# Rework of the reciprocal-denominator round trip through DRAM, and a later slot for the decay computation

A Trainium2 kernel in raw Bass, reviewed for correctness before it was run.

## The reference

~~~python
import numpy as np
import jax
import jax.numpy as jnp
def _softmax(x, axis=-1):
    return jax.nn.softmax(x, axis=axis)
def _gelu(x):
    return jax.nn.gelu(x, approximate=True)
def _silu(x):
    return jax.nn.silu(x)
def _sigmoid(x):
    return jax.nn.sigmoid(x)
def _layernorm(x, axis=-1, eps=1e-05):
    m = jnp.mean(x, axis=axis, keepdims=True)
    v = jnp.var(x, axis=axis, keepdims=True)
    return (x - m) / jnp.sqrt(v + eps)
def _scatter_add(tgt, idx, src, axis=0):
    return tgt.at[idx].add(src)
def _segment_sum(src, seg, n):
    return jax.ops.segment_sum(src, seg, n)
kernel_name = 'mk_prb_d1_jaxref_r8_d4958e'
def setup_inputs(seed: int=0):
    np.random.seed(seed)
    _w = jnp.asarray
    def _L0_attn_setup():
        import jax, jax.numpy as jnp
        import numpy as np
        H = 16
        EPS_DEN = 1e-06
        def _decay_scan(x, decay, init):
            xT = jnp.moveaxis(x, 2, 0)
            def step(s, xt):
                s = decay * s + xt
                return (s, s)
            _, ys = jax.lax.scan(step, init, xT)
            return jnp.moveaxis(ys, 0, 2)
        def _phi(z):
            return jax.nn.elu(z) + 1.0
        def _reference_tuple_inner(x, w_qkv, w_out, decay_param):
            B, T, Hid = x.shape
            D = Hid // H
            qkv = x @ w_qkv
            q, k, v = jnp.split(qkv, 3, axis=-1)
            def to_bhtd(t):
                return t.reshape(B, T, H, D).transpose(0, 2, 1, 3)
            q = _phi(to_bhtd(q))
            k = _phi(to_bhtd(k))
            v = to_bhtd(v)
            decay = jax.nn.sigmoid(decay_param).reshape(1, H, 1)
            init = jnp.zeros((B, H, D), dtype=x.dtype)
            running_kv = _decay_scan(k * v, decay, init)
            running_ksum = _decay_scan(k, decay, init)
            den = jnp.clip(jnp.sum(q * running_ksum, axis=-1, keepdims=True), EPS_DEN, None)
            out = q * running_kv / den
            out = out.transpose(0, 2, 1, 3).reshape(B, T, Hid) @ w_out
            new_kv = running_kv[:, :, -1, :]
            new_ksum = running_ksum[:, :, -1, :]
            return (out, new_kv, new_ksum)
        key = jax.random.key(seed)
        k1, k2, k3 = jax.random.split(key, 3)
        x = jax.random.normal(k1, (2, 512, 256), dtype=jnp.float32)
        w_qkv = jax.random.normal(k2, (256, 768), dtype=jnp.float32) * 0.02
        w_out = jax.random.normal(k3, (256, 256), dtype=jnp.float32) * 0.02
        decay_param = jnp.full((H,), 0.95, dtype=jnp.float32)
        return {'x': x, 'w_qkv': w_qkv, 'w_out': w_out, 'decay_param': decay_param}
    _L0_attn_in = _L0_attn_setup()
    def _L0_ffn_setup():
        import jax, jax.numpy as jnp
        import numpy as np
        B, S, D, F, E, K = (2, 256, 256, 512, 8, 1)
        def _silu_mul(gu):
            g, u = jnp.split(gu, 2, axis=-1)
            return jax.nn.silu(g) * u
        def _moe_forward(hidden_states, router_w, w_gate_up, w_down, shared_gate_up, shared_down, top_k=K):
            b, s, d = hidden_states.shape
            x = hidden_states.reshape(-1, d)
            router_logits = x @ router_w.T
            topk_vals, topk_ids = jax.lax.top_k(router_logits, top_k)
            gate = jax.nn.sigmoid(topk_vals.astype(jnp.float32)).astype(x.dtype)
            xs = (x[:, None, :] * gate[:, :, None]).reshape(-1, d)
            ids_flat = topk_ids.reshape(-1)
            n_experts = w_gate_up.shape[0]
            def body(acc, inp):
                wg, wd, e = inp
                h = _silu_mul(xs @ wg)
                o = h @ wd
                mask = (ids_flat == e)[:, None]
                return (acc + jnp.where(mask, o, jnp.zeros((), o.dtype)), None)
            acc0 = jnp.zeros_like(xs)
            routed, _ = jax.lax.scan(body, acc0, (w_gate_up, w_down, jnp.arange(n_experts)))
            routed = routed.reshape(-1, top_k, d).sum(1)
            shared = _silu_mul(x @ shared_gate_up) @ shared_down
            return (routed + shared).reshape(b, s, d)
        key = jax.random.key(seed)
        ks = jax.random.split(key, 6)
        scale = 0.02
        return {'hidden_states': jax.random.normal(ks[0], (B, S, D), jnp.float32), 'router_w': jax.random.normal(ks[1], (E, D), jnp.float32) * scale, 'w_gate_up': jax.random.normal(ks[2], (E, D, 2 * F), jnp.float32) * scale, 'w_down': jax.random.normal(ks[3], (E, F, D), jnp.float32) * scale, 'shared_gate_up': jax.random.normal(ks[4], (D, 2 * F), jnp.float32) * scale, 'shared_down': jax.random.normal(ks[5], (F, D), jnp.float32) * scale}
    _L0_ffn_in = _L0_ffn_setup()
    _d = {'L0_attn_x': _L0_attn_in['x'], 'L0_attn_w_qkv': _L0_attn_in['w_qkv'], 'L0_attn_w_out': _L0_attn_in['w_out'], 'L0_attn_decay_param': _L0_attn_in['decay_param'], 'L0_ffn_router_w': _L0_ffn_in['router_w'], 'L0_ffn_w_gate_up': _L0_ffn_in['w_gate_up'], 'L0_ffn_w_down': _L0_ffn_in['w_down'], 'L0_ffn_shared_gate_up': _L0_ffn_in['shared_gate_up'], 'L0_ffn_shared_down': _L0_ffn_in['shared_down']}
    _x0 = _d['L0_attn_x']
    _d['L0_attn_x'] = jax.random.normal(jax.random.fold_in(jax.random.key(seed), 1), (1, 1024, 256), dtype=_x0.dtype)
    del _x0
    return _d
def reference(L0_attn_x, L0_attn_w_qkv, L0_attn_w_out, L0_attn_decay_param, L0_ffn_router_w, L0_ffn_w_gate_up, L0_ffn_w_down, L0_ffn_shared_gate_up, L0_ffn_shared_down):
    def _L0_attn_ref(x, w_qkv, w_out, decay_param):
        import jax, jax.numpy as jnp
        import numpy as np
        H = 16
        EPS_DEN = 1e-06
        def _decay_scan(x, decay, init):
            xT = jnp.moveaxis(x, 2, 0)
            def step(s, xt):
                s = decay * s + xt
                return (s, s)
            _, ys = jax.lax.scan(step, init, xT)
            return jnp.moveaxis(ys, 0, 2)
        def _phi(z):
            return jax.nn.elu(z) + 1.0
        def _reference_tuple_inner(x, w_qkv, w_out, decay_param):
            B, T, Hid = x.shape
            D = Hid // H
            qkv = x @ w_qkv
            q, k, v = jnp.split(qkv, 3, axis=-1)
            def to_bhtd(t):
                return t.reshape(B, T, H, D).transpose(0, 2, 1, 3)
            q = _phi(to_bhtd(q))
            k = _phi(to_bhtd(k))
            v = to_bhtd(v)
            decay = jax.nn.sigmoid(decay_param).reshape(1, H, 1)
            init = jnp.zeros((B, H, D), dtype=x.dtype)
            running_kv = _decay_scan(k * v, decay, init)
            running_ksum = _decay_scan(k, decay, init)
            den = jnp.clip(jnp.sum(q * running_ksum, axis=-1, keepdims=True), EPS_DEN, None)
            out = q * running_kv / den
            out = out.transpose(0, 2, 1, 3).reshape(B, T, Hid) @ w_out
            new_kv = running_kv[:, :, -1, :]
            new_ksum = running_ksum[:, :, -1, :]
            return (out, new_kv, new_ksum)
        return _reference_tuple_inner(x, w_qkv, w_out, decay_param)[0]
    def _L0_ffn_ref(hidden_states, router_w, w_gate_up, w_down, shared_gate_up, shared_down):
        import jax, jax.numpy as jnp
        import numpy as np
        B, S, D, F, E, K = (2, 256, 256, 512, 8, 1)
        def _silu_mul(gu):
            g, u = jnp.split(gu, 2, axis=-1)
            return jax.nn.silu(g) * u
        def _moe_forward(hidden_states, router_w, w_gate_up, w_down, shared_gate_up, shared_down, top_k=K):
            b, s, d = hidden_states.shape
            x = hidden_states.reshape(-1, d)
            router_logits = x @ router_w.T
            topk_vals, topk_ids = jax.lax.top_k(router_logits, top_k)
            gate = jax.nn.sigmoid(topk_vals.astype(jnp.float32)).astype(x.dtype)
            xs = (x[:, None, :] * gate[:, :, None]).reshape(-1, d)
            ids_flat = topk_ids.reshape(-1)
            n_experts = w_gate_up.shape[0]
            def body(acc, inp):
                wg, wd, e = inp
                h = _silu_mul(xs @ wg)
                o = h @ wd
                mask = (ids_flat == e)[:, None]
                return (acc + jnp.where(mask, o, jnp.zeros((), o.dtype)), None)
            acc0 = jnp.zeros_like(xs)
            routed, _ = jax.lax.scan(body, acc0, (w_gate_up, w_down, jnp.arange(n_experts)))
            routed = routed.reshape(-1, top_k, d).sum(1)
            shared = _silu_mul(x @ shared_gate_up) @ shared_down
            return (routed + shared).reshape(b, s, d)
        return _moe_forward(hidden_states, router_w, w_gate_up, w_down, shared_gate_up, shared_down)
    x = L0_attn_x
    xn = _layernorm(x, axis=-1)
    x = x + _L0_attn_ref(xn, L0_attn_w_qkv, L0_attn_w_out, L0_attn_decay_param) + _L0_ffn_ref(xn, L0_ffn_router_w, L0_ffn_w_gate_up, L0_ffn_w_down, L0_ffn_shared_gate_up, L0_ffn_shared_down)
    return x
_drawn_inputs = setup_inputs
def setup_inputs(seed=0):
    import zlib
    import numpy as np
    out = dict(_drawn_inputs(seed))
    spreads = {'L0_attn_decay_param': (0.949999988079071, 0.6)}
    factors = {'L0_attn_w_qkv': 23.297,
     'L0_attn_w_out': 23.071,
     'L0_ffn_router_w': 6.562,
     'L0_ffn_w_gate_up': 6.115,
     'L0_ffn_w_down': 6.098,
     'L0_ffn_shared_gate_up': 8.0,
     'L0_ffn_shared_down': 8.0}
    for name, (base, spread) in spreads.items():
        noise = np.random.default_rng([zlib.crc32(name.encode()), seed]).standard_normal(out[name].shape)
        drawn = base * np.exp(spread * noise) if base else spread * noise
        out[name] = jnp.asarray(drawn.astype(out[name].dtype))
    for name, factor in factors.items():
        out[name] = (out[name] * factor).astype(out[name].dtype)
    return out
~~~

## The kernel before

This version passed the check below.

Parts that the change does not touch are left out, as marked.

~~~python
from contextlib import ExitStack
import concourse.bass as bass
from concourse import mybir
ALU = mybir.AluOpType
ACT = mybir.ActivationFunctionType
AX = mybir.AxisListType
F32 = mybir.dt.float32
F32R = mybir.dt.float32r
BF16 = mybir.dt.bfloat16
I32 = mybir.dt.int32
P = 128
HEADS = 16
EPS_LN = 1e-5
EPS_DEN = 1e-6
SLOTS = 144
HS = SLOTS // 2
WARM = 14
def build(nc, x, w_qkv, w_out, decay_param, router_w, w_gate_up, w_down, shared_gate_up, shared_down, out):
    _, T, D = x.shape
    E, _, F2 = w_gate_up.shape
    F = F2 // 2
    NT = T // P
    KC = D // P
    FC = F // P
    NH = T // 512
    TH = NT // NH
    HC = HEADS // KC
    HD = D // HEADS
    TILES = (T + E * (SLOTS - 1)) // SLOTS
    STEPS = (T - 1) // SLOTS
    ROWS = (TILES + 3) * SLOTS
    x_rows = x.rearrange("a (i p) d -> p (a i) d", p=P)
    out_rows = out.rearrange("a (i p) d -> p (a i) d", p=P)
    sorted_rows = nc.dram_tensor("sorted_rows", (ROWS, D), F32, kind="Internal").ap()
    rden_rows = nc.dram_tensor("rden_rows", (HEADS, T), F32, kind="Internal").ap()
    den_rows = nc.dram_tensor("den_rows", (NT * HEADS, P), F32, kind="Internal").ap()
    with ExitStack() as ctx:
        def sb(name, shape, dt):
            return ctx.enter_context(nc.sbuf_tensor(name, shape, dt))
        def sem(name):
            return ctx.enter_context(nc.semaphore(name))
        ident = sb("ident", [P, P], F32)
        before = sb("before", [P, P], BF16)
        ones = sb("ones", [P, P], BF16)
        nothing = sb("nothing", [P, P], BF16)
        eps = sb("eps", [P, 1], F32)
        root_eps = sb("root_eps", [P, 1], F32)
        exp_eps = sb("exp_eps", [P, 1], F32)
        head_of = sb("head_of", [P, KC, HEADS], F32)
        head_r = sb("head_r", [P, KC, HEADS], F32R)
        spread = sb("spread", [HEADS, KC, P], F32)
        em = sb("em", [P, E], F32)
        em_int = sb("em_int", [P, E], I32)
        steps_int = sb("steps_int", [P, E, STEPS + 1], I32)
        steps = sb("steps", [P, E, STEPS + 1], F32)
        restart = sb("restart", [P, E, NT], F32)
        ones8 = sb("ones8", [P, E], F32)
        ZK = 16
        ZW = ROWS * D // P // ZK
        zeros = sb("zeros", [P, ZW], F32)
        x_sb = sb("x_sb", [P, NT, D], F32)
        xn = sb("xn", [P, NT, D], F32)
        bn = sb("bn", [P, NT, 6], F32)
        mv = sb("mv", [P, NT, 2], F32)
        ve = sb("ve", [P, NT], F32)
        sd = sb("sd", [P, NT], F32)
# ... lines 67 to 71 left out
        xT_lo = sb("xT_lo", [P, KC, T], F32R)
        router = sb("router", [E, D], F32)
        rT = sb("rT", [P, KC, 2, E], F32R)
        logits = sb("logits", [P, E, NT], F32)
# ... lines 76 to 95 left out
        wout = sb("wout", [P, KC, D], F32)
        dec_h = sb("dec_h", [HEADS, 1], F32)
        dec_in = sb("dec_in", [HEADS, 1], F32)
        dec_e = sb("dec_e", [HEADS, 1], F32)
        dec_1 = sb("dec_1", [HEADS, 1], F32)
        decay = sb("decay", [P, KC], F32)
        ez = sb("ez", [P, 2, 512], F32)
        rz = sb("rz", [P, 2, 512], F32)
# ... lines 104 to 140 left out
        ps = ctx.enter_context(nc.psum_tensor("ps", [P, 8, 512], F32))
        ROUTE = 6
# ... lines 143 to 244 left out
        LAST = NH * FC - 1
# ... lines 246 to 253 left out
        def _(sp):
            def x_load(n):
                two = slice(2 * n, 2 * n + 2)
                sp.dma_start(x_sb[:, two, :], x_rows[:, two, :]).then_inc(s_x[n - TH // 2], 16)
            def w_load(j, s_w):
                cols = slice(j * D, (j + 1) * D)
                sp.dma_start(wqkv[:, :, cols], w_qkv.rearrange("(c p) n -> p c n", p=P)[:, :, cols]).then_inc(s_w, 16)
            for i in range(0, TH, 2):
                sp.dma_start(x_sb[:, i, :], x_rows[:, i, :]).then_inc(s_xt[i], 16)
            w_load(1, s_wk)
            sp.wait_ge(s_xt[TH - 2], 16)
            sp.wait_ge(s_xt[TH - 1], 16)
            w_load(2, s_wv)
            x_load(2)
# ... lines 268 to 272 left out
            sp.dma_start(sorted_rows.rearrange("r d -> (r d)").rearrange("(p k w) -> p k w", p=P, k=ZK),
                         zeros[:, :].unsqueeze(1).broadcast_to([P, ZK, ZW])).then_inc(s_zero, 16)
            sp.dma_start(sdn[:, :, :], shared_down.rearrange("(c p) n -> p c n", p=P)).then_inc(s_sdn, 16)
            sp.dma_start(wout[:, :, :], w_out.rearrange("(c p) n -> p c n", p=P)).then_inc(s_wout, 16)
# ... lines 277 to 308 left out
            for i in range(NT):
                sp.wait_ge(s_fin, i + 1)
                sp.dma_start(out_rows[:, i, :], x_sb[:, i, :]).then_inc(s_out, 16)
            sp.wait_ge(s_out, 16 * NT)
        @block.gpsimd
        def _(pool):
# ... lines 315 to 319 left out
            pool.memset(head_of[:, :, :], 1.0).then_inc(s_const, 1)
            pool.memset(spread[:, :, :], 1.0).then_inc(s_const, 1)
            pool.wait_ge(s_const, 5)
            pool.affine_select(out=ident[:, :], in_=ident[:, :], compare_op=ALU.not_equal, fill=1.0,
# ... lines 324 to 326 left out
            pool.affine_select(out=head_of[:, :, :], in_=head_of[:, :, :], compare_op=ALU.is_ge, fill=0.0,
                               base=0, pattern=[[P, KC], [-HD, HEADS]], channel_multiplier=1).then_inc(s_const, 1)
            pool.affine_select(out=spread[:, :, :], in_=spread[:, :, :], compare_op=ALU.is_ge, fill=0.0,
                               base=0, pattern=[[P, KC], [1, P]], channel_multiplier=-HD).then_inc(s_const, 1)
            pool.wait_ge(s_const, 9)
            pool.affine_select(out=head_of[:, :, :], in_=head_of[:, :, :], compare_op=ALU.is_ge, fill=0.0,
                               base=HD - 1, pattern=[[-P, KC], [HD, HEADS]], channel_multiplier=-1).then_inc(s_const, 1)
            pool.affine_select(out=spread[:, :, :], in_=spread[:, :, :], compare_op=ALU.is_ge, fill=0.0,
                               base=HD - 1, pattern=[[-P, KC], [-1, P]], channel_multiplier=HD).then_inc(s_const, 1)
            pool.iota(em_int[:, :], pattern=[[1, E]], base=-E, channel_multiplier=0).then_inc(s_const, 1)
            pool.iota(steps_int[:, :, :], pattern=[[0, E], [SLOTS, STEPS + 1]], base=0,
# ... lines 338 to 352 left out
            for i in range(NT):
                pool.wait_ge(s_xs, i + 1)
                pool.indirect_dma_start(sorted_rows, bass.IndirectOffsetOnAxis(ap=slot_row[:, i:i + 1], axis=0),
                                        xn[:, i, :], None).then_inc(s_scatter, 16)
            pool.wait_ge(s_plan, 1)
            total = pool.value_load(plan[0:1, E - 1:E], min_val=E, max_val=TILES)
# ... lines 359 to 370 left out
            pool.sem_inc(s_stored, 1)
            pool.wait_ge(s_stored, 1)
            for i in range(NT):
                pool.indirect_dma_start(y_tok[:, i, :], None, sorted_rows,
                                        bass.IndirectOffsetOnAxis(ap=slot_row[:, i:i + 1], axis=0)).then_inc(s_gather[i], 16)
            for i in range(NT):
                pool.wait_ge(s_gather[i], 16)
        @block.scalar
        def _(act):
            A = nc.scalar.activation
            def norm(n):
                act.wait_ge(s_rstd, n + 1)
                for i in range(n * TH + 3, (n + 1) * TH):
                    A(xn[:, i, :], x_sb[:, i, :], ACT.Identity, scale=rstd[:, i:i + 1], bias=shift[:, i:i + 1]).then_inc(s_xna, 1)
            def x_hi(n):
                for c in range(KC):
                    act.wait_ge(s_xT, n * KC + c + 1)
                    A(xT_hi[:, c, n * 512:(n + 1) * 512], ps[:, 4 + c, :], ACT.Copy).then_inc(s_xhi, 1)
            act.dma_start(x_sb[:, 1, :], x_rows[:, 1, :]).then_inc(s_xt[1], 16)
            act.dma_start(dec_in[:, :], decay_param.rearrange("(h o) -> h o", o=1)).then_inc(s_dec, 16)
            act.dma_start(x_sb[:, 3, :], x_rows[:, 3, :]).then_inc(s_xt[3], 16)
            act.dma_start(router[:, :], router_w).then_inc(s_router, 16)
            act.wait_ge(s_dec, 16)
            A(dec_e[:, :], dec_in[:, :], ACT.Exp, scale=-1.0).then_inc(s_dece, 1)
            act.wait_ge(s_const, 1)
            A(root_eps[:, :], eps[:, :], ACT.Sqrt)
            act.wait_ge(s_var, 1)
            A(sd[:, 0:TH], mv[:, 0:TH, 1], ACT.Sqrt, bias=eps[:, 0:1]).then_inc(s_sd, 1)
            act.wait_ge(s_wk, 16)
            A(wqkv_hi[:, :, D:2 * D], wqkv[:, :, D:2 * D], ACT.Copy).then_inc(s_whk, 1)
            norm(0)
            act.wait_ge(s_rT, 1)
            A(rT[:, :, 0, :], ps[:, 7, 0:KC * E].rearrange("p (c e) -> p c e", e=E), ACT.Copy).then_inc(s_rhi, 1)
            x_hi(0)
            act.wait_ge(s_wv, 16)
            A(wqkv_hi[:, :, 2 * D:3 * D], wqkv[:, :, 2 * D:3 * D], ACT.Copy).then_inc(s_whv, 1)
            act.wait_ge(s_wq, 16)
            A(wqkv_hi[:, :, 0:D], wqkv[:, :, 0:D], ACT.Copy).then_inc(s_whq, 1)
            act.wait_ge(s_var, 2)
            A(sd[:, TH:NT], mv[:, TH:NT, 1], ACT.Sqrt, bias=eps[:, 0:1]).then_inc(s_sd, 1)
            A(exp_eps[:, :], eps[:, :], ACT.Exp)
            norm(1)
            x_hi(1)
            def scale_tokens(tiles):
                act.wait_ge(s_xT, NH * KC)
                act.wait_ge(s_slot, 1)
                for i in tiles:
                    A(xn[:, i, :], xn[:, i, :], ACT.Identity, scale=gate[:, i:i + 1]).then_inc(s_xs, 1)
            for a in range(2 * NH):
                for j, t in ((0, 3 * a), (1, 3 * a + 2)):
                    act.wait_ge(s_qkv, t + 1)
                    if a >= 1:
                        act.wait_ge((s_k, s_q)[j], a)
                    A(rz[:, j, :], ps[:, t % 4, :], ACT.Relu, scale=-1.0).then_inc(s_relu, 1)
                    act.wait_ge(s_relu, 2 * a + j + 1)
                    A(ez[:, j, :], rz[:, j, :], ACT.Exp, scale=-1.0).then_inc(s_er, 1)
                    if t == 2:
                        act.wait_ge(s_wlk, 1)
                        act.wait_ge(s_wlv, 1)
# ... lines 430 to 436 left out
                    if t == 5:
                        act.wait_ge(s_top, 1)
                        A(gexp[:, :], top[:, :], ACT.Exp, scale=-1.0).then_inc(s_gexp, 1)
                    if t in (8, 9):
                        scale_tokens({8: range(0, 3), 9: range(3, NT)}[t])
# ... lines 442 to 475 left out
                    act.wait_ge(s_gup, 2 * t + (h + 1))
                    A(act_sb[:, h, 0:2 * SLOTS], ps[:, 2 * h, 0:2 * SLOTS], ACT.Silu).then_inc(s_silu, 1)
                sorted_copy(t + 2, 4)
                act.wait_ge(s_down, t + 1)
                A(yT[:, :, :], ps[:, 5:7, 0:SLOTS], ACT.Copy).then_inc(s_yT, 1)
            def den_copy(n):
                act.wait_ge(s_den, n + 1)
                A(den_h[:, n * 512:(n + 1) * 512], ps[0:HEADS, den_bank[n], :], ACT.Copy).then_inc(s_denc, 1)
            den_copy(0)
            den_copy(1)
            hidden_hi(LAST - 1)
            act.wait_ge(s_denc, NH)
            act.dma_start(den_rows.rearrange("(i h) t -> h i t", h=HEADS), den_h.rearrange("h (i t) -> h i t", t=P)).then_inc(s_denst, 16)
            expert_tile(0)
            act.wait_ge(s_denst, 16)
            act.dma_start(den[:, :], den_rows).then_inc(s_denld, 16)
            expert_tile(1)
            act.wait_ge(s_rden, 1)
            act.dma_start(rden_rows.rearrange("h (i t) -> i h t", t=P), rden[:, :]).then_inc(s_rdram, 16)
            expert_tile(2)
            expert_tile(3)
            act.wait_ge(s_rdram, 16)
            for c in range(KC):
                act.dma_start(rspread[:, c, :],
                              rden_rows[c * HC:(c + 1) * HC, :].unsqueeze(1).broadcast_to([HC, HD, T])).then_inc(s_spread, 16)
            expert_tile(4)
            expert_tile(5)
            for c in range(KC):
                act.wait_ge(s_att, c + 1)
                A(att_hi[:, c, :], kvsum[:, c, :], ACT.Copy).then_inc(s_atth, 1)
            expert_tile(6)
            with act.Fori(E - 1, total) as t:
                expert_tile(t)
            gate_silu(LAST)
            hidden_hi(LAST)
        @block.vector
        def _(dve):
            steps_done = [0]
            def mark(ins):
                steps_done[0] += 1
                ins.then_inc(s_dve, 1)
                return steps_done[0]
            def need(step):
                dve.wait_ge(s_dve, step)
            def link(ins):
                need(mark(ins))
            V = nc.vector
            def statistics(i):
                if i < TH:
                    dve.wait_ge(s_xt[i], 16)
                elif i % 2 == 0:
                    dve.wait_ge(s_x[(i - TH) // 2], 16)
                return V.bn_stats(bn[:, i, :], x_sb[:, i, :])
            def aggregate(i):
                return V.bn_aggr(mv[:, i, :], bn[:, i, :])
            def variances(n, tiles):
# ... lines 532 to 534 left out
                dve.wait_ge(s_var, n + 1)
                h = slice(n * TH, (n + 1) * TH)
                V.tensor_scalar(ve[:, h], mv[:, h, 1], EPS_LN, None, ALU.add)
            def normalise(n):
                h = slice(n * TH, (n + 1) * TH)
                dve.wait_ge(s_sd, n + 1)
                link(V.reciprocal(rs[:, h], sd[:, h]))
                link(V.scalar_tensor_tensor(rt[:, h], rs[:, h], -0.5, rs[:, h], ALU.mult, ALU.mult))
                link(V.tensor_tensor(rt[:, h], rt[:, h], ve[:, h], ALU.mult))
                link(V.scalar_tensor_tensor(rstd[:, h], rt[:, h], 1.5, rs[:, h], ALU.add, ALU.mult))
                V.scalar_tensor_tensor(shift[:, h], mv[:, h, 0], -1.0, rstd[:, h], ALU.mult, ALU.mult).then_inc(s_rstd, 1)
                for i in range(n * TH, n * TH + 3):
                    V.tensor_scalar(xn[:, i, :], x_sb[:, i, :], mv[:, i, 0:1], rstd[:, i:i + 1], ALU.subtract, ALU.mult).then_inc(s_xn, 1)
            def x_lo(n):
                cols = slice(n * 512, (n + 1) * 512)
                for c in range(KC):
                    dve.wait_ge(s_xhi, 2 * n + c + 1)
                    V.tensor_tensor(xT_lo[:, c, cols], ps[:, 4 + c, :], xT_hi[:, c, cols].bitcast(F32), ALU.subtract).then_inc(s_xlo, 1)
            def w_lo(j):
                cols = slice(j * D, (j + 1) * D)
                return V.tensor_tensor(wqkv_lo[:, :, cols], wqkv[:, :, cols], wqkv_hi[:, :, cols].bitcast(F32), ALU.subtract)
            em_b = em[:, :].unsqueeze(2).broadcast_to([P, E, NT])
            flat = "p e i -> p (e i)"
            def choose():
                dve.wait_ge(s_logit, 1)
                link(V.tensor_reduce(logits[:, :, :], logit_ps, AX.X, ALU.add))
                V.tensor_reduce(top[:, :], logits[:, :, :].rearrange("p e i -> p i e"), AX.X, ALU.max).then_inc(s_top, 1)
                dve.wait_ge(s_top, 1)
                link(V.tensor_tensor(is_top[:, :, :], logits[:, :, :], top[:, :].unsqueeze(1).broadcast_to([P, E, NT]), ALU.is_equal))
                dve.wait_ge(s_const, 19)
                link(V.tensor_tensor(cand[:, :, :], is_top[:, :, :], em_b, ALU.mult))
                link(V.tensor_reduce(first[:, :], cand[:, :, :].rearrange("p e i -> p i e"), AX.X, ALU.min))
                V.tensor_tensor(chosen[:, :, :], em_b, first[:, :].unsqueeze(1).broadcast_to([P, E, NT]), ALU.is_equal).then_inc(s_chosen, 1)
            def place():
                dve.wait_ge(s_rank, 1)
                up = mark(V.tensor_tensor_scan(upto[:, :, :].rearrange(flat), restart[:, :, :].rearrange(flat), count_ps, 0.0, ALU.mult, ALU.add))
                dve.wait_ge(s_gexp, 1)
                one = mark(V.tensor_scalar(gone[:, :], gexp[:, :], 1.0, None, ALU.add))
                need(up)
                more = mark(V.tensor_tensor(over[:, :, :], upto[:, :, NT - 1:NT].broadcast_to([P, E, STEPS + 1]), steps[:, :, :], ALU.is_gt))
                at = mark(V.tensor_tensor(pos[:, :, :].rearrange(flat), upto[:, :, :].rearrange(flat), rank_ps, ALU.add))
                need(more)
                own = mark(V.tensor_reduce(tiles_of[:, :], over[:, :, :], AX.X, ALU.add))
                need(one)
                V.reciprocal(gate[:, :], gone[:, :])
                need(own)
                link(V.tensor_tensor_scan(tiles_upto[:, :], ones8[:, :], tiles_of[:, :], 0.0, ALU.mult, ALU.add))
                link(V.tensor_tensor(base[:, :], tiles_upto[:, :], tiles_of[:, :], ALU.subtract))
                need(at)
                link(V.scalar_tensor_tensor(pos[:, :, :], base[:, :].unsqueeze(2).broadcast_to([P, E, NT]), float(SLOTS), pos[:, :, :], ALU.mult, ALU.add))
                link(V.tensor_tensor(pos[:, :, :], pos[:, :, :], chosen[:, :, :], ALU.mult))
                link(V.tensor_reduce(slot[:, :], pos[:, :, :].rearrange("p e i -> p i e"), AX.X, ALU.add))
                V.tensor_scalar(slot_row[:, :], slot[:, :], float(SLOTS), None, ALU.add).then_inc(s_slot, 1)
                V.tensor_copy(plan[:, :], tiles_upto[0:1, :]).then_inc(s_plan, 1)
            for i in range(TH):
                here = mark(statistics(i))
                if i:
                    need(last)
                    aggregate(i - 1)
                last = here
            need(last)
            variances(0, [TH - 1])
            normalise(0)
            dve.wait_ge(s_dece, 1)
            link(V.tensor_scalar(dec_1[:, :], dec_e[:, :], 1.0, None, ALU.add))
            V.reciprocal(dec_h[:, :], dec_1[:, :]).then_inc(s_dech, 1)
            dve.wait_ge(s_whk, 1)
            w_lo(1).then_inc(s_wlk, 1)
            for i in range(TH, TH + 2):
                statistics(i)
            x_lo(0)
            dve.wait_ge(s_decp, 1)
            V.tensor_copy(decay[:, :], ps[:, 3, 0:KC]).then_inc(s_decay, 1)
            dve.wait_ge(s_rhi, 1)
            V.tensor_tensor(rT[:, :, 1, :], ps[:, 7, 0:KC * E].rearrange("p (c e) -> p c e", e=E),
                            rT[:, :, 0, :].bitcast(F32), ALU.subtract).then_inc(s_rlo, 1)
            dve.wait_ge(s_whv, 1)
            w_lo(2).then_inc(s_wlv, 1)
            for i in range(TH + 2, NT):
                ins = statistics(i)
            link(ins)
            variances(1, range(TH, NT))
            normalise(1)
            dve.wait_ge(s_wlk, 1)
            dve.wait_ge(s_wlv, 1)
            dve.wait_ge(s_wlq, 1)
            dve.wait_ge(s_lrow, 1)
            V.tensor_copy(lrow[:, 0, :], ps[0:2 * E, ROUTE, :]).then_inc(s_lcopy, 1)
            x_lo(1)
            def half(a):
                return a % 2, slice(a // 2 * 512, (a // 2 + 1) * 512)
            def k_scan(a):
                c, cols = half(a)
                dve.wait_ge(s_kv, a + 1)
                dve.wait_ge(s_decay, 1)
                if a >= KC:
                    dve.wait_ge(s_ks, a - KC + 1)
                V.tensor_tensor_scan(ksum[:, c, cols], decay[:, c:c + 1].broadcast_to([P, 512]), ksum[:, c, cols],
                                     ksum[:, c, cols.start - 1:cols.start] if a >= KC else 0.0, ALU.mult, ALU.add).then_inc(s_ks, 1)
            for a in range(2 * NH):
                c, cols = half(a)
                dve.wait_ge(s_er, 2 * a + 1)
                V.scalar_tensor_tensor(ksum[:, c, cols], ps[:, (3 * a) % 4, :], 1.0, ez[:, 0, :], ALU.add, ALU.max).then_inc(s_k, 1)
                dve.wait_ge(s_qkv, 3 * a + 2)
                dve.wait_ge(s_k, a + 1)
                V.tensor_tensor(kvsum[:, c, cols], ksum[:, c, cols], ps[:, (3 * a + 1) % 4, :], ALU.mult).then_inc(s_kv, 1)
                if a == 2 * NH - 1:
                    k_scan(0)
                dve.wait_ge(s_er, 2 * a + 2)
                V.scalar_tensor_tensor(q_sb[:, c, cols], ps[:, (3 * a + 2) % 4, :], 1.0, ez[:, 1, :], ALU.add, ALU.max).then_inc(s_q, 1)
                if a == 0:
                    choose()
                if a == 1:
                    place()
                if a == KC:
                    for h in range(KC):
                        dve.wait_ge(s_shi, h + 1)
                        V.tensor_tensor(sgu_lo[:, h, :], sgu[:, h, :], sgu_hi[:, h, :].bitcast(F32), ALU.subtract).then_inc(s_slo, 1)
            k_scan(1)
            def kv_scan(a):
                c, cols = half(a)
                dve.wait_ge(s_kv, a + 1)
                if a >= KC:
                    dve.wait_ge(s_kvs, a - KC + 1)
                V.tensor_tensor_scan(kvsum[:, c, cols], decay[:, c:c + 1].broadcast_to([P, 512]), kvsum[:, c, cols],
                                     kvsum[:, c, cols.start - 1:cols.start] if a >= KC else 0.0, ALU.mult, ALU.add).then_inc(s_kvs, 1)
            def q_ksum(a):
                c, cols = half(a)
                dve.wait_ge(s_ks, 2 * NH)
                dve.wait_ge(s_q, a + 1)
                V.tensor_tensor(ksum[:, c, cols], q_sb[:, c, cols], ksum[:, c, cols], ALU.mult).then_inc(s_qk, 1)
            def qk_low(n):
                cols = slice(n * 512, (n + 1) * 512)
                for c in range(KC):
                    dve.wait_ge(s_qkh, n * KC + c + 1)
# ... lines 670 to 695 left out
            def rows_copy(t, b, stored):
                dve.wait_ge(s_yback, t + 1)
                if stored is not None:
                    dve.wait_ge(s_ystore[b], stored)
                V.tensor_copy(yrow[:, b, :, :].rearrange("p j d -> p (j d)"), ps[0:HS, 7, :]).then_inc(s_yrow, 1)
# ... lines 701 to 714 left out
            link(V.tensor_scalar(den[:, :], den[:, :], EPS_DEN, None, ALU.max))
            V.reciprocal(rden[:, :], den[:, :]).then_inc(s_rden, 1)
            kv_scan(2)
            first_tile(2)
# ... lines 719 to 727 left out
            first_tile(5)
            dve.wait_ge(s_spread, 16 * KC)
            dve.wait_ge(s_qkv_sum, KC)
            for c in range(KC):
                V.tensor_tensor(kvsum[:, c, :], kvsum[:, c, :], rspread[:, c, :], ALU.mult).then_inc(s_att, 1)
            first_tile(6)
            for c in range(KC):
# ... lines 735 to 740 left out
            hidden_lo(LAST)
            for i in range(NT + TH):
                if i < NT:
                    dve.wait_ge(s_gather[i], 16)
                    V.tensor_tensor(x_sb[:, i, :], x_sb[:, i, :], y_tok[:, i, :], ALU.add).then_inc(s_sum, 1)
                if i >= TH:
                    dve.wait_ge(s_acc, i - TH + 1)
                    dve.wait_ge(s_sum, i - TH + 1)
                    V.tensor_tensor(x_sb[:, i - TH, :], x_sb[:, i - TH, :], ps[:, i - TH, 0:D], ALU.add).then_inc(s_fin, 1)
        @block.tensor
        def _(pe):
            mm = nc.tensor.matmul
            tr = nc.tensor.transpose
            def transpose_tokens(n):
                if n:
                    pe.wait_ge(s_xlo, 2)
                for c in range(KC):
                    for j in (0, 3, 1, 2):
                        if c == 0:
                            if j == 3:
                                pe.wait_ge(s_xna, n + 1)
                            else:
                                pe.wait_ge(s_xn, 3 * n + j + 1)
                        ins = tr(ps[:, 4 + c, j * P:(j + 1) * P], xn[:, n * TH + j, c * P:(c + 1) * P], ident[:, :])
                    ins.then_inc(s_xT, 1)
            def router_logits(n):
                pe.wait_ge(s_rlo, 1)
                if n:
                    pe.wait_ge(s_lcopy, 1)
                cols = slice(n * 512, (n + 1) * 512)
                both = ps[0:2 * E, ROUTE, :]
                pe.wait_ge(s_xhi, 2 * n + 2)
                for c in range(KC):
                    mm(both, rT[:, c, :, :].rearrange("p h e -> p (h e)"), xT_hi[:, c, cols], start=(c == 0), stop=False, skip_group_check=True)
                for c in range(KC):
                    pe.wait_ge(s_xlo, 2 * n + c + 1)
                    ins = mm(both[0:E, :], rT[:, c, 0, :], xT_lo[:, c, cols], start=False, stop=(c == KC - 1), skip_group_check=True)
                ins.then_inc(s_lrow, 1)
            def transpose_logits():
                pe.wait_ge(s_lcopy, NH)
                for i in range(NT):
                    n, j = i // TH, i % TH
                    ins = tr(ps[:, 7, i * 2 * E:(i + 1) * 2 * E], lrow[:, n, j * P:(j + 1) * P], ident[0:2 * E, 0:2 * E])
                ins.then_inc(s_logit, 1)
            def ranks():
                pe.wait_ge(s_chosen, 1)
                pick = chosen[:, :, :].rearrange("p e i -> p (e i)")
                mm(rank_ps, before[:, :], pick, start=True, stop=True)
                mm(count_ps, ones[:, :], pick, start=True, stop=True).then_inc(s_rank, 1)
            def qkv_tile(t):
                a, j = t // 3, (1, 2, 0)[t % 3]
                n, c = a // 2, a % 2
                if t == 0:
                    pe.wait_ge(s_whk, 1)
                elif t < 3:
                    pe.wait_ge((s_whv, s_whq)[t - 1], 1)
                if t:
                    pe.wait_ge(s_xlo, 2 * n + 2)
                if t == 3:
                    pe.wait_ge(s_decay, 1)
                if t >= 4:
                    u = t - 4
                    pe.wait_ge((s_k, s_kv, s_q)[u % 3], u // 3 + 1)
                rows = slice(n * 512, (n + 1) * 512)
                cols = slice(j * D + c * P, j * D + (c + 1) * P)
                o = ps[:, t % 4, :]
                def hi_hi():
                    for kc in range(KC):
                        if t == 0:
                            pe.wait_ge(s_xhi, kc + 1)
                        mm(o, wqkv_hi[:, kc, cols], xT_hi[:, kc, rows], start=(kc == 0), stop=False)
                def hi_lo(last):
                    for kc in range(KC):
                        if t == 0:
                            pe.wait_ge(s_xlo, kc + 1)
                        ins = mm(o, wqkv_hi[:, kc, cols], xT_lo[:, kc, rows], start=False, stop=last and kc == KC - 1)
                    return ins
                def lo_hi(last):
                    if t < 3:
                        pe.wait_ge((s_wlk, s_wlv, s_wlq)[t], 1)
                    for kc in range(KC):
                        ins = mm(o, wqkv_lo[:, kc, cols], xT_hi[:, kc, rows], start=False, stop=last and kc == KC - 1)
                    return ins
                hi_hi()
                if t == 0:
                    lo_hi(False)
                    ins = hi_lo(True)
                else:
                    hi_lo(False)
                    ins = lo_hi(True)
                ins.then_inc(s_qkv, 1)
            def shared_tile(k, u):
# ... lines 833 to 851 left out
            def denominators(n):
                cols = slice(n * 512, (n + 1) * 512)
                pe.wait_ge(s_qkl, KC * (n + 1))
                o = ps[0:HEADS, den_bank[n], :]
                for c in range(KC):
                    mm(o, head_r[:, c, :], qk_hi[:, c, cols], start=(c == 0), stop=False)
                    ins = mm(o, head_r[:, c, :], qk_lo[:, c, cols], start=False, stop=(c == KC - 1))
                ins.then_inc(s_den, 1)
            def transpose_sorted(bank, s_load, loaded):
# ... lines 861 to 863 left out
                        col = c * SLOTS + j * HS
                        ins = tr(ps[:, bank, col:col + HS], xg[:, j, c * P:(c + 1) * P], ident[0:HS, 0:HS])
                ins.then_inc(s_xgT, 1)
            def transpose_back(copied):
                pe.wait_ge(s_yT, copied)
                for c in range(KC):
                    for j in range(2):
                        ins = tr(ps[0:HS, 7, j * D + c * P:j * D + (c + 1) * P], yT[:, c, j * HS:(j + 1) * HS], ident[:, :])
                ins.then_inc(s_yback, 1)
            pe.wait_ge(s_const, 3)
            with pe.Fori(0, WARM) as _i:
                mm(ps[:, 0, :], ones[:, :], ones[:, :].unsqueeze(1).broadcast_to([P, 4, P]), start=True, stop=True)
            pe.wait_ge(s_const, 11)
            pe.wait_ge(s_router, 16)
            for c in range(KC):
                ins = tr(ps[:, 7, c * E:(c + 1) * E], router[:, c * P:(c + 1) * P], ident[0:E, 0:E])
            ins.then_inc(s_rT, 1)
            transpose_tokens(0)
            pe.wait_ge(s_dech, 1)
            for c in range(KC):
                ins = mm(ps[:, 3, c:c + 1], spread[:, c, :], dec_h[:, :], start=True, stop=True)
            ins.then_inc(s_decp, 1)
            for t in range(3):
                qkv_tile(t)
            router_logits(0)
            transpose_tokens(1)
            qkv_tile(3)
            router_logits(1)
            qkv_tile(4)
            transpose_logits()
            qkv_tile(5)
            qkv_tile(6)
            ranks()
            for t in range(7, 12):
                qkv_tile(t)
            ends = []
            def read_end():
                e = len(ends)
                ends.append(pe.value_load(plan[0:1, e:e + 1], min_val=e + 1, max_val=TILES))
            pe.wait_ge(s_plan, 1)
            for k in range(LAST):
                for u in range(2):
                    shared_tile(k, u)
                    if len(ends) < E:
                        read_end()
            pe.wait_ge(s_sh, LAST - 1)
            for n in range(NH):
                denominators(n)
            for e in range(E):
                p = e % 2
                pe.wait_ge(s_gu[p], 16 * (e // 2) + 16)
                with pe.Fori(ends[e - 1] if e else 0, ends[e]) as t:
                    pe.wait_ge(s_xgc, t + 1)
                    for h in range(2):
                        if e == 0 and h == 1:
                            pe.wait_ge(s_denc, NH)
                        for u in range(2):
                            for f in (2 * h, 2 * h + 1):
                                for kc in range(KC):
                                    col = u * F + f * P
                                    ins = mm(ps[:, 2 * h + u, (f % 2) * SLOTS:(f % 2 + 1) * SLOTS],
                                             gu[p][:, kc, col:col + P], xgT[:, kc, :], start=(kc == 0), stop=(kc == KC - 1))
                        ins.then_inc(s_gup, 1)
# ... lines 927 to 933 left out
                    for h in range(2):
                        pe.wait_ge(s_hr, 2 * t + (h + 1))
                        for c in range(KC):
                            for f in (2 * h, 2 * h + 1):
                                ins = mm(ps[:, 5 + c, 0:SLOTS], dn[p][:, f, c * P:(c + 1) * P], hr[:, f, :],
                                         start=(f == 0), stop=(f == FC - 1))
                    ins.then_inc(s_down, 1)
            total = ends[E - 1]
            def shared_down(i, fs):
                n, rows = i // TH, slice(i % TH * P, (i % TH + 1) * P)
                for f in fs:
                    three(ps[:, i, 0:D], hT_hi[n][:, f, rows], hT_lo[n][:, f, rows], sdn_hi[:, f, :], sdn_lo[:, f, :], f == 0, False)
            def attention_out(i):
                rows = slice(i * P, (i + 1) * P)
                for c in range(KC):
                    ins = three(ps[:, i, 0:D], att_hi[:, c, rows], att_lo[:, c, rows], wout_hi[:, c, :], wout_lo[:, c, :], False, c == KC - 1)
# ... lines 950 to 967 left out
_INS = ['L0_attn_x', 'L0_attn_w_qkv', 'L0_attn_w_out', 'L0_attn_decay_param', 'L0_ffn_router_w', 'L0_ffn_w_gate_up',
        'L0_ffn_w_down', 'L0_ffn_shared_gate_up', 'L0_ffn_shared_down']
_OUTS = [((1, 1024, 256), 'float32')]
def kernel(**inputs):
# ... lines 972 to 977 left out
    for name in _INS:
        a = _np.ascontiguousarray(inputs[name])
        arrays[f"in_{name}_dram"] = a
        args.append(nc.dram_tensor(f"in_{name}_dram", a.shape, _mybir.dt.from_np(a.dtype), kind="ExternalInput").ap())
    for i, (shape, dtype) in enumerate(_OUTS):
        dt = _mybir.dt.from_np(_np.dtype(dtype))
        args.append(nc.dram_tensor(f"out_{i}_dram", shape, dt, kind="ExternalOutput").ap())
# ... lines 985 to 988 left out
~~~

## The change

The change writes the reciprocal denominators to DRAM already repeated over the 16 channels of each head, one store per token tile, so that the load into `rspread` becomes a plain 128-row copy. It also takes the decay computation off the start of the kernel. The sigmoid's Exp now stands where a dummy Exp used to load the table, and the decay matmul goes to spare columns of PSUM bank 7 after the router logits. The token and router loads on the ACT queue are issued ahead of the decay parameter.

~~~diff
--- before.py
+++ after.py
@@ -31,9 +31,9 @@
     ROWS = (TILES + 3) * SLOTS
     x_rows = x.rearrange("a (i p) d -> p (a i) d", p=P)
     out_rows = out.rearrange("a (i p) d -> p (a i) d", p=P)
     sorted_rows = nc.dram_tensor("sorted_rows", (ROWS, D), F32, kind="Internal").ap()
-    rden_rows = nc.dram_tensor("rden_rows", (HEADS, T), F32, kind="Internal").ap()
+    rden_rows = nc.dram_tensor("rden_rows", (HEADS, HD, T), F32, kind="Internal").ap()
     den_rows = nc.dram_tensor("den_rows", (NT * HEADS, P), F32, kind="Internal").ap()
     with ExitStack() as ctx:
         def sb(name, shape, dt):
             return ctx.enter_context(nc.sbuf_tensor(name, shape, dt))
@@ -44,9 +44,8 @@
         ones = sb("ones", [P, P], BF16)
         nothing = sb("nothing", [P, P], BF16)
         eps = sb("eps", [P, 1], F32)
         root_eps = sb("root_eps", [P, 1], F32)
-        exp_eps = sb("exp_eps", [P, 1], F32)
         head_of = sb("head_of", [P, KC, HEADS], F32)
         head_r = sb("head_r", [P, KC, HEADS], F32R)
         spread = sb("spread", [HEADS, KC, P], F32)
         em = sb("em", [P, E], F32)
@@ -385,14 +384,12 @@
             def x_hi(n):
                 for c in range(KC):
                     act.wait_ge(s_xT, n * KC + c + 1)
                     A(xT_hi[:, c, n * 512:(n + 1) * 512], ps[:, 4 + c, :], ACT.Copy).then_inc(s_xhi, 1)
-            act.dma_start(x_sb[:, 1, :], x_rows[:, 1, :]).then_inc(s_xt[1], 16)
+            for i in range(1, TH, 2):
+                act.dma_start(x_sb[:, i, :], x_rows[:, i, :]).then_inc(s_xt[i], 16)
+            act.dma_start(router[:, :], router_w).then_inc(s_router, 16)
             act.dma_start(dec_in[:, :], decay_param.rearrange("(h o) -> h o", o=1)).then_inc(s_dec, 16)
-            act.dma_start(x_sb[:, 3, :], x_rows[:, 3, :]).then_inc(s_xt[3], 16)
-            act.dma_start(router[:, :], router_w).then_inc(s_router, 16)
-            act.wait_ge(s_dec, 16)
-            A(dec_e[:, :], dec_in[:, :], ACT.Exp, scale=-1.0).then_inc(s_dece, 1)
             act.wait_ge(s_const, 1)
             A(root_eps[:, :], eps[:, :], ACT.Sqrt)
             act.wait_ge(s_var, 1)
             A(sd[:, 0:TH], mv[:, 0:TH, 1], ACT.Sqrt, bias=eps[:, 0:1]).then_inc(s_sd, 1)
@@ -407,9 +404,10 @@
             act.wait_ge(s_wq, 16)
             A(wqkv_hi[:, :, 0:D], wqkv[:, :, 0:D], ACT.Copy).then_inc(s_whq, 1)
             act.wait_ge(s_var, 2)
             A(sd[:, TH:NT], mv[:, TH:NT, 1], ACT.Sqrt, bias=eps[:, 0:1]).then_inc(s_sd, 1)
-            A(exp_eps[:, :], eps[:, :], ACT.Exp)
+            act.wait_ge(s_dec, 16)
+            A(dec_e[:, :], dec_in[:, :], ACT.Exp, scale=-1.0).then_inc(s_dece, 1)
             norm(1)
             x_hi(1)
             def scale_tokens(tiles):
                 act.wait_ge(s_xT, NH * KC)
@@ -490,15 +488,16 @@
             act.wait_ge(s_denst, 16)
             act.dma_start(den[:, :], den_rows).then_inc(s_denld, 16)
             expert_tile(1)
             act.wait_ge(s_rden, 1)
-            act.dma_start(rden_rows.rearrange("h (i t) -> i h t", t=P), rden[:, :]).then_inc(s_rdram, 16)
+            for i in range(NT):
+                heads = slice(i * HEADS, (i + 1) * HEADS)
+                act.dma_start(rden_rows[:, :, i * P:(i + 1) * P], rden[heads, :].unsqueeze(1).broadcast_to([HEADS, HD, P])).then_inc(s_rdram, 16)
             expert_tile(2)
             expert_tile(3)
             act.wait_ge(s_rdram, 16)
             for c in range(KC):
-                act.dma_start(rspread[:, c, :],
-                              rden_rows[c * HC:(c + 1) * HC, :].unsqueeze(1).broadcast_to([HC, HD, T])).then_inc(s_spread, 16)
+                act.dma_start(rspread[:, c, :], rden_rows.rearrange("(c h) d t -> c (h d) t", c=KC)[c]).then_inc(s_spread, 16)
             expert_tile(4)
             expert_tile(5)
             for c in range(KC):
                 act.wait_ge(s_att, c + 1)
@@ -594,18 +593,13 @@
                 last = here
             need(last)
             variances(0, [TH - 1])
             normalise(0)
-            dve.wait_ge(s_dece, 1)
-            link(V.tensor_scalar(dec_1[:, :], dec_e[:, :], 1.0, None, ALU.add))
-            V.reciprocal(dec_h[:, :], dec_1[:, :]).then_inc(s_dech, 1)
             dve.wait_ge(s_whk, 1)
             w_lo(1).then_inc(s_wlk, 1)
             for i in range(TH, TH + 2):
                 statistics(i)
             x_lo(0)
-            dve.wait_ge(s_decp, 1)
-            V.tensor_copy(decay[:, :], ps[:, 3, 0:KC]).then_inc(s_decay, 1)
             dve.wait_ge(s_rhi, 1)
             V.tensor_tensor(rT[:, :, 1, :], ps[:, 7, 0:KC * E].rearrange("p (c e) -> p c e", e=E),
                             rT[:, :, 0, :].bitcast(F32), ALU.subtract).then_inc(s_rlo, 1)
             dve.wait_ge(s_whv, 1)
@@ -614,8 +608,11 @@
                 ins = statistics(i)
             link(ins)
             variances(1, range(TH, NT))
             normalise(1)
+            dve.wait_ge(s_dece, 1)
+            link(V.tensor_scalar(dec_1[:, :], dec_e[:, :], 1.0, None, ALU.add))
+            V.reciprocal(dec_h[:, :], dec_1[:, :]).then_inc(s_dech, 1)
             dve.wait_ge(s_wlk, 1)
             dve.wait_ge(s_wlv, 1)
             dve.wait_ge(s_wlq, 1)
             dve.wait_ge(s_lrow, 1)
@@ -642,8 +639,10 @@
                     k_scan(0)
                 dve.wait_ge(s_er, 2 * a + 2)
                 V.scalar_tensor_tensor(q_sb[:, c, cols], ps[:, (3 * a + 2) % 4, :], 1.0, ez[:, 1, :], ALU.add, ALU.max).then_inc(s_q, 1)
                 if a == 0:
+                    dve.wait_ge(s_decp, 1)
+                    V.tensor_copy(decay[:, :], ps[:, 7, 256:256 + KC]).then_inc(s_decay, 1)
                     choose()
                 if a == 1:
                     place()
                 if a == KC:
@@ -777,8 +776,9 @@
                     ins = mm(both[0:E, :], rT[:, c, 0, :], xT_lo[:, c, cols], start=False, stop=(c == KC - 1), skip_group_check=True)
                 ins.then_inc(s_lrow, 1)
             def transpose_logits():
                 pe.wait_ge(s_lcopy, NH)
+                pe.wait_ge(s_decay, 1)
                 for i in range(NT):
                     n, j = i // TH, i % TH
                     ins = tr(ps[:, 7, i * 2 * E:(i + 1) * 2 * E], lrow[:, n, j * P:(j + 1) * P], ident[0:2 * E, 0:2 * E])
                 ins.then_inc(s_logit, 1)
@@ -795,10 +795,8 @@
                 elif t < 3:
                     pe.wait_ge((s_whv, s_whq)[t - 1], 1)
                 if t:
                     pe.wait_ge(s_xlo, 2 * n + 2)
-                if t == 3:
-                    pe.wait_ge(s_decay, 1)
                 if t >= 4:
                     u = t - 4
                     pe.wait_ge((s_k, s_kv, s_q)[u % 3], u // 3 + 1)
                 rows = slice(n * 512, (n + 1) * 512)
@@ -878,18 +876,19 @@
             for c in range(KC):
                 ins = tr(ps[:, 7, c * E:(c + 1) * E], router[:, c * P:(c + 1) * P], ident[0:E, 0:E])
             ins.then_inc(s_rT, 1)
             transpose_tokens(0)
-            pe.wait_ge(s_dech, 1)
-            for c in range(KC):
-                ins = mm(ps[:, 3, c:c + 1], spread[:, c, :], dec_h[:, :], start=True, stop=True)
-            ins.then_inc(s_decp, 1)
             for t in range(3):
                 qkv_tile(t)
             router_logits(0)
             transpose_tokens(1)
             qkv_tile(3)
             router_logits(1)
+            pe.wait_ge(s_dech, 1)
+            pe.wait_ge(s_rlo, 1)
+            for c in range(KC):
+                ins = mm(ps[:, 7, 256 + c:257 + c], spread[:, c, :], dec_h[:, :], start=True, stop=True)
+            ins.then_inc(s_decp, 1)
             qkv_tile(4)
             transpose_logits()
             qkv_tile(5)
             qkv_tile(6)
~~~

## The check

The check is the build for the chip, then a run in the instruction-level simulator with its race detector on. The run must end, and the outputs must be finite and agree with the reference within bounds. The ways it can end:

A. it passes
B. a data race: two accesses to the same memory (SBUF, PSUM or DRAM) that nothing orders, a PSUM bank conflict among them
C. a semaphore race: a wait that different increments can meet, or an increment or clear that is not ordered with a wait and can change what the wait sees
D. deadlock or hang: instructions wait on each other for ever, whether the build finds the cycle, the simulator stops, or the run times out
E. NaN or inf turns up in an output or on the way
F. wrong values: finite, but they differ from the reference by more than the check allows
G. a read of memory that was never written or still holds another tile's data, or an access out of bounds
H. the build refuses the kernel: no space, an operand or instruction that the hardware rules do not allow, or a check of the builder such as low-precision accumulation
I. the chip stops the program with an error

## The review, before the run

The constants are T=1024, D=256, NT=8, NH=2, TH=4, KC=2, HEADS=16, HD=16 and HC=8.

**Denominator round trip (least trusted).** The single store of `rden` is now a loop of `NT` = 8 DMAs. Each ends in `.then_inc(s_rdram, 16)`, so the complete count is 128. The only wait shown, ahead of the `rspread` loads, is still `act.wait_ge(s_rdram, 16)`.

- Sixteen is one eighth of the total. All eight stores are issued back to back, with nothing between them that orders their completions. Any one of them, or a mixture of partial increments, can satisfy the wait.
- Each load reads `rden_rows.rearrange("(c h) d t -> c (h d) t", c=KC)[c]`. That covers all 1024 tokens, so it depends on all eight stores.
- Sharing the ACT queue does not help. The Trainium skill's "DMA: Bandwidth & Descriptors" says that two DMAs through one engine or queue are not ordered, and that only the full completion count shows the data has landed.
- The rest of the kernel follows this rule. `s_xt[i]` and `s_gather[i]` are one semaphore per DMA, and `s_out` and `s_spread` are waited at their full totals (`16 * NT`, `16 * KC`).
- `expert_tile(2)` and `expert_tile(3)` stand between the stores and the wait. The data has therefore probably landed in simulated time, and the values would come out right. That is timing, not an order.
- The needed wait is `16 * NT`. A checker can report this at the wait, where different increments can meet 16, or at the load, as a DRAM race on `rden_rows`. The wait executes first.

**Layout of the same path.** `rden` partition `i*16+h` goes to `rden_rows[h, :, i*128:(i+1)*128]`, repeated over d. Row `h*16+d` of chunk c then holds head `c*8+h`, as before. Source and destination are both [16, 16, 128]. The broadcast has the same form as the `zeros` store. This is safe.

**Decay in bank 7.**
- The earlier contents of bank 7 are the router transposes, in columns 0 to 15. ACT reads them (`s_rhi`), then DVE (`s_rlo`). PE waits `s_rlo` before writing columns 256 and 257.
- DVE waits `s_decp` before its copy.
- `transpose_logits` now waits `s_decay`, so PE does not write bank 7 during that copy. `qkv_tile(4)` between them writes bank 0.
- The second `start=True` clears bits, not the data of column 256.
- All 128 partitions are written, so the copy reads no unwritten PSUM.

**Bank 3.** The removed `s_decay` wait at `t == 3` protected the old columns. `qkv_tile(3)` is now the first user of that bank in the code shown.

**Deadlock.**
- ACT's Exp needs only `s_dec` and comes after the second `sd`. DVE waits `s_dece` after `normalise(1)`, which needs that `sd`.
- PE's `s_dech` wait comes after `router_logits(1)`, which needs `s_lcopy` 1 and `s_xlo` 4. DVE supplies both before its main loop.
- At a=0 DVE waits `s_decp`, and PE reaches that without any increment from later DVE work. `qkv_tile(4)` needs `s_k` 1, which is already given. `choose()` comes after `s_decay`. No cycle is found.

**Scan operand.** `decay` is first read in `k_scan(0)` at a=3, behind `dve.wait_ge(s_decay, 1)`.

**Other points.**
- The `range(1, TH, 2)` loads are tiles 1 and 3, the same semaphores as before.
- `dec_1` and `dec_h` remain linked through `s_dve`.
- `exp_eps` had no consumer in the code shown.
- The sigmoid arithmetic is unchanged.

Everything except the `s_rdram` count closes. The remaining doubt is which report comes first, or whether a checker accepts the wait because every increment had already landed.

A 10%, B 28%, C 56%, D 2%, E 0.5%, F 1.5%, G 1%, H 1%, I 0%.

Forecast: C

## The result

The version failed with a semaphore race.

~~~text
SemaphoreRace: Activation (I-729) waits for semaphore $169 s_rdram >= 16, which can be met by Activation (I-704) (incremented it to 16) and also by Activation (I-711) (incremented it to 128): on hardware the wait may pass after either.
~~~

## The repair

A later version passed the same check. Against the failing version:

~~~diff
--- before.py
+++ after.py
@@ -26,19 +26,19 @@
     TH = NT // NH
     HC = HEADS // KC
     HD = D // HEADS
     TILES = (T + E * (SLOTS - 1)) // SLOTS
     STEPS = (T - 1) // SLOTS
     ROWS = (TILES + 3) * SLOTS
     x_rows = x.rearrange("a (i p) d -> p (a i) d", p=P)
     out_rows = out.rearrange("a (i p) d -> p (a i) d", p=P)
     sorted_rows = nc.dram_tensor("sorted_rows", (ROWS, D), F32, kind="Internal").ap()
-    rden_rows = nc.dram_tensor("rden_rows", (HEADS, HD, T), F32, kind="Internal").ap()
+    rden_rows = nc.dram_tensor("rden_rows", (NT * D, P), F32, kind="Internal").ap()
     den_rows = nc.dram_tensor("den_rows", (NT * HEADS, P), F32, kind="Internal").ap()
     with ExitStack() as ctx:
         def sb(name, shape, dt):
             return ctx.enter_context(nc.sbuf_tensor(name, shape, dt))
         def sem(name):
             return ctx.enter_context(nc.semaphore(name))
         ident = sb("ident", [P, P], F32)
         before = sb("before", [P, P], BF16)
         ones = sb("ones", [P, P], BF16)
@@ -483,26 +483,25 @@
             den_copy(1)
             hidden_hi(LAST - 1)
             act.wait_ge(s_denc, NH)
             act.dma_start(den_rows.rearrange("(i h) t -> h i t", h=HEADS), den_h.rearrange("h (i t) -> h i t", t=P)).then_inc(s_denst, 16)
             expert_tile(0)
             act.wait_ge(s_denst, 16)
             act.dma_start(den[:, :], den_rows).then_inc(s_denld, 16)
             expert_tile(1)
             act.wait_ge(s_rden, 1)
-            for i in range(NT):
-                heads = slice(i * HEADS, (i + 1) * HEADS)
-                act.dma_start(rden_rows[:, :, i * P:(i + 1) * P], rden[heads, :].unsqueeze(1).broadcast_to([HEADS, HD, P])).then_inc(s_rdram, 16)
+            act.dma_start(rden_rows.rearrange("(q d) t -> q d t", d=HD), rden[:, :].unsqueeze(1).broadcast_to([NT * HEADS, HD, P])).then_inc(s_rdram, 16)
             expert_tile(2)
             expert_tile(3)
             act.wait_ge(s_rdram, 16)
             for c in range(KC):
-                act.dma_start(rspread[:, c, :], rden_rows.rearrange("(c h) d t -> c (h d) t", c=KC)[c]).then_inc(s_spread, 16)
+                act.dma_start(rspread[:, c, :].rearrange("p (i t) -> p i t", i=NT),
+                              rden_rows.rearrange("(i c p) t -> c p i t", c=KC, p=P)[c]).then_inc(s_spread, 16)
             expert_tile(4)
             expert_tile(5)
             for c in range(KC):
                 act.wait_ge(s_att, c + 1)
                 A(att_hi[:, c, :], kvsum[:, c, :], ACT.Copy).then_inc(s_atth, 1)
             expert_tile(6)
             with act.Fori(E - 1, total) as t:
                 expert_tile(t)
             gate_silu(LAST)
~~~

## Which parts matter

Each of these was run through the same check:

- only the part of the repair at lines 35 to 35 (from `rden_rows = nc.dram_tensor("rden_rows", (HEADS, HD, T), F32, kind="Int`) of the failing version: was refused by the build ("IndexError: too many indices for AP: access pattern is 2-dimensional, but 3 were indexed /   line 984, in kernel: build(nc, *args) /   line 377, in build: @block.scalar")
- only the part of the repair at lines 492 to 494 (from `for i in range(NT):`) of the failing version: was refused by the build ("ValueError: Input dims and shape must have the same length. input_dims = [["q", "d"], ["t"]], input_shape = [16, 16, 1024] /   line 982, in kernel: build(nc, *args) /   line 377, in build: @block.scalar")
- only the part of the repair at lines 499 to 499 (from `act.dma_start(rspread[:, c, :], rden_rows.rearrange("(c h) d t -> c (h`) of the failing version: was refused by the build ("ValueError: Input dims and shape must have the same length. input_dims = [["i", "c", "p"], ["t"]], input_shape = [16, 16, 1024] /   line 985, in kernel: build(nc, *args) /   line 377, in build: @block.scalar")
- the repair without its part at lines 35 to 35 (from `rden_rows = nc.dram_tensor("rden_rows", (HEADS, HD, T), F32, kind="Int`) of the failing version: was refused by the build ("ValueError: Input dims and shape must have the same length. input_dims = [["q", "d"], ["t"]], input_shape = [16, 16, 1024] /   line 983, in kernel: build(nc, *args) /   line 377, in build: @block.scalar")
- the repair without its part at lines 492 to 494 (from `for i in range(NT):`) of the failing version: was refused by the build ("IndexError: too many indices for AP: access pattern is 2-dimensional, but 3 were indexed /   line 985, in kernel: build(nc, *args) /   line 377, in build: @block.scalar")
- the repair without its part at lines 499 to 499 (from `act.dma_start(rspread[:, c, :], rden_rows.rearrange("(c h) d t -> c (h`) of the failing version: was refused by the build ("ValueError: Input dims and shape must have the same length. input_dims = [["c", "h"], ["d"], ["t"]], input_shape = [2048, 128] /   line 982, in kernel: build(nc, *args) /   line 377, in build: @block.scalar")

## Why

**The fault.** The change replaced one store of `rden` by a loop, `for i in range(NT):`. Each of its DMAs ends in `.then_inc(s_rdram, 16)`. With NT = T // P = 1024 // 128 = 8, `s_rdram` climbs to 8 × 16 = 128. The wait ahead of the `rspread` loads stayed as it was: `act.wait_ge(s_rdram, 16)`. Sixteen was the complete count for the single store, but it is only one store's worth for eight.

**How the message comes about.** The tool names two increments that can meet the wait: I-704, which brought the semaphore to 16, and I-711, which brought it to 128. The numbers 704 to 711 are eight in a row, matching the eight stores, so they are most simply read as trips i = 0 and i = 7. The stores are issued back to back by ACT with no wait between them, so a mixture of their partial increments can make up 16. A threshold of 16 therefore does not say which store has landed. `expert_tile(2)` and `expert_tile(3)` stand between the stores and the wait, but neither is shown to wait for any of the eight.

**What hangs on the wait.** Each load read `rden_rows.rearrange("(c h) d t -> c (h d) t", c=KC)[c]`. It takes all 1024 tokens of a chunk's heads and so needs the output of all eight stores.

**What the repair does.** It returns to one DMA, which stores `rden[:, :].unsqueeze(1).broadcast_to([NT * HEADS, HD, P])` with one increment of 16. The existing wait is again for the full count, so this is a cure and not a silenced check: the wait now passes only when the whole store is complete.

The other two lines fit the DRAM layout and the loads to this store. The DRAM tensor becomes `(NT * D, P)`, 2048 rows of 128. Partition q = i·16 + h of `rden` fills rows q·16 + d, that is i·256 + h·16 + d. The load through `"(i c p) t -> c p i t"` takes row i·256 + c·128 + p, so partition p of chunk c holds head c·8 + p // 16 in token tile i, the layout the failing version also aimed at.

**What the partial runs decide.** They do not isolate the synchronisation. All six were refused by the build, because the old and new shapes of `rden_rows` do not mix. They show only that the three parts belong together. That the store loop carries the fault rests on the tool message and the arithmetic.

**What has nothing to do with it.** The repair leaves untouched the later decay computation, its move to bank 7, the order of the ACT loads and the removal of `exp_eps`. The repaired version passed with all of them.

**A smaller repair.** Keeping the failing layout and waiting with `act.wait_ge(s_rdram, 16 * NT)` should also do (not run). The passing version already waits this way for `s_out`, at `16 * NT`.

**Not settled.** No run shows whether the loads would have read incomplete data in the simulator, or whether a data race on `rden_rows` would have been reported next.

## On a chip

The fault could do harm on a chip: the wait could pass on one store's increments or on a mixture of partial ones, and the loads would then read rows of `rden_rows` not yet written, giving wrong attention output. This rests on the Trainium skill, "DMA: Bandwidth & Descriptors", which reports stale reads when DMAs in flight share one semaphore. How often it would happen here, with two expert tiles before the wait, is not shown.

## The review in hindsight

The review was right, in cause and in letter. The deciding step was to multiply the increment by the trips of the new loop, "so the complete count is 128", and to set that beside the unchanged `act.wait_ge(s_rdram, 16)`. It then refused to take the shared ACT queue or the two expert tiles as an order: "That is timing, not an order."

It also foresaw the choice between a report at the wait and one at the load, and preferred the wait because it executes first. The tool did report the wait.

Its clearances of the decay path, bank 7 and bank 3 agree with the repaired version, which keeps those lines and passes. Its proposed threshold of `16 * NT` is a different route from the repair and was not run.

## What to carry to other kernels

When one DMA is split into a loop of DMAs on the same semaphore, multiply the increment by the trip count and compare the product with every wait on that semaphore, including waits the diff does not touch. While those transfers are in flight together, a wait for less than the total identifies no particular one, even if all were issued from one queue; the Trainium skill's DMA page says that only full completion counts order them. Wait for the total, give each transfer its own semaphore and wait on each one the reader needs, or reshape the data so that one DMA does the work.
